# A change to a kernel

A Trainium2 kernel in Tile for eight cores. Each change is traced through the code before it is run; then its result is given, and at the end why.

## The kernel

This version passes the check below. Parts that the changes do not touch are left out, as marked.

~~~python
import concourse.bass as bass
import concourse.tile as tile
from concourse import mybir
from concourse.masks import make_identity
DT = mybir.dt
BF = DT.bfloat16
F32 = DT.float32
AF = mybir.ActivationFunctionType
ALU = mybir.AluOpType
AX = mybir.AxisListType
GROUPS = [list(range(8))]
NT = 2304
HS = 31
RT = 62
NTL = 38
NPAD = RT * NTL
NKP = 4
NQ = 8
PIECES = [(0, 2176), (2176, 2304)]
def input_shard_spec():
    ax = ("core_a", "core_b", "hbm")
    return {
        "x": (("core_b", "hbm"), None, None, None),
        "L0_conv_cos": ("core_a", None, None),
        "L0_conv_sin": ("core_a", None, None),
        "L0_conv_mask": (ax, None, None),
        "L0_conv_bv": (ax,),
        "L0_conv_dw_w": (None, None, None, ax),
        "L0_conv_dw_b": (ax,),
    }
def kernel(tc, ins, outs):
    nc = tc.nc
    pid = nc.partition_id()
    half = pid // 4
# ... lines 35 to 40 left out
    dram = tc.tile_pool(name="dram", bufs=1, space=bass.MemoryType.DRAM)
    dp = dram.__enter__()
    def cct(shape, dtype, name):
        return cp.tile(shape, dtype, name=name)
    ident = cct([128, 128], BF, "ident")
# ... lines 46 to 48 left out
    ones = cct([128, 128], BF, "ones")
# ... lines 50 to 52 left out
    eps5 = cct([128, 1], F32, "eps5")
# ... lines 54 to 78 left out
    G = cct([128, 128], BF, "G")
# ... lines 80 to 91 left out
    sendP = dp.tile([8, 16, NT], BF, name="sendP")
    sendO = [dp.tile([8, 16, n1 - n0], BF, name=f"sendO{j}") for j, (n0, n1) in enumerate(PIECES)]
    sendL = [dp.tile([8, n1 - n0], BF, name=f"sendL{j}") for j, (n0, n1) in enumerate(PIECES)]
    tmpL = dp.tile([8, PIECES[0][1]], BF, name="tmpL")
    loopc = tc.sbuf_pool(name="loopc", bufs=1)
    lc = loopc.__enter__()
    KP = [lc.tile([128, 2, NT], BF, name=f"kp{j}") for j in range(NKP)]
    Q = [lc.tile([128, 2, 2, 32], BF, name=f"q{j}") for j in range(NQ)]
    VA = lc.tile([128, 18, 4, 32], BF, name="va")
    C = lc.tile([128, NT], BF, name="c")
    QXN = (15, NTL - 15)
    QX1 = [lc.tile([128, 2, RT * n], BF, name=f"qx{j}") for j, n in enumerate(QXN)]
    dm = lc.tile([128, 2, 32], BF, name="dm")
    mask = ins["L0_conv_mask"]
    def load_kp(t):
        for h in range(2):
            m0 = t * RT + HS * h
            r = min(HS, NT - m0)
            if r > 0:
                nc.sync.dma_start(out=KP[t % NKP][64 * h + 33:64 * h + 33 + r], in_=mask[0, m0:m0 + r, :].unsqueeze(1).to_broadcast([r, 2, NT]))
    def build_q(t):
        qj = 0 if t < QXN[0] else 1
        o = (t - QXN[0] * qj) * RT
        nc.gpsimd.tensor_mul(Q[t % NQ][:], QX1[qj][:, :, o:o + 32].unsqueeze(2).to_broadcast([128, 2, 2, 32]),
                             dm[:].unsqueeze(1).to_broadcast([128, 2, 2, 32]))
    pro = tc.sbuf_pool(name="pro", bufs=1)
    pp = pro.__enter__()
    sendK, sendQ, sendT = [dp.tile([8, 16, 1152], BF, name=n) for n in ("sendK", "sendQ", "sendT")]
    recvK, recvQ = [dp.tile([128, 1152], BF, name=n) for n in ("recvK", "recvQ")]
    recvT = pp.tile([128, 24, 48], BF, name="recvT")
    recvV = pp.tile([128, 8, 144], BF, name="recvV")
    MS = mybir.EngineType
    with tc.sbuf_pool(name="pro2", bufs=2) as pp2, tc.psum_pool(name="props", bufs=1) as ps:
        xt = pp2.tile([128, 18, 128], BF, name="xt", bufs=1)
        sc2 = pp2.tile([128, 2, 9, 16], BF, name="sc2", bufs=1)
        wall = pp2.tile([128, 3, 128], BF, name="wall", bufs=1)
        brow = pp.tile([1, 2, 128], BF, name="brow")
        bown = pp.tile([1, 2, 16], BF, name="bown")
        dww = pp.tile([25, 16], BF, name="dww")
        xv = xf.rearrange("(p i) c -> p i c", i=18)
        nc.sync.dma_start(out=xt[:, 0:9], in_=xv[:, 0:9])
        nc.scalar.dma_start(out=xt[:, 9:18], in_=xv[:, 9:18])
        for k, nm in enumerate(("L0_conv_cos", "L0_conv_sin")):
            nc.sync.dma_start(out=sc2[:, k], in_=ins[nm][:, :, :].rearrange("h w d -> (h w) d").rearrange("(p i) d -> p i d", i=9))
        nc.sync.dma_start(out=wall[:, 1, :], in_=ins["L0_conv_Wk"][:, :])
        nc.sync.dma_start(out=wall[:, 0, :], in_=ins["L0_conv_Wq"][:, :])
        nc.sync.dma_start(out=brow[:, 1, :], in_=ins["L0_conv_bk"][:].unsqueeze(0))
        nc.sync.dma_start(out=brow[:, 0, :], in_=ins["L0_conv_bq"][:].unsqueeze(0))
        fl = pp.tile([128, 2, 256], BF, name="fl")
        WL = pp2.tile([128, 2, 2, 128], BF, name="WL", bufs=1)
        br4 = pp.tile([1, 2, 2, 128], BF, name="br4")
        BO = pp.tile([1, 2, 8, 16], BF, name="BO")
        gm = pp.tile([128, 128], F32, name="gm")
        VP = pp.tile([128, 53, 52], BF, name="VP")
        dw8 = pp.tile([25, 8, 16], BF, name="dw8")
        mv = pp.tile([128, 2], F32, name="mv")
        xT = pp2.tile([128, NT], BF, name="xT", bufs=1)
        xTv = xT[:].rearrange("c (p i) -> c p i", i=18)
        xn = pp2.tile([128, 1152], BF, name="xn", bufs=1)
        CS = [pp2.tile([128, 128, 9], BF, name=f"CS{k}", bufs=1) for k in range(2)]
        C = [pp2.tile([128, 1152], BF, name=f"C{k}", bufs=1) for k in range(2)]
        VT = pp2.tile([128, 1152], BF, name="VT", bufs=1)
        Vt = pp2.tile([128, 8, 9, 16], BF, name="Vt", bufs=1)
        st = pp2.tile([128, 6, 6], F32, name="st", bufs=1)
        warm0 = pp.tile([1, 1], F32, name="warm0")
        def rot4(dst, src, s, f):
            nc.gpsimd.tensor_scalar(dst[:, s, 0, :], src[:, s, :], f, None, ALU.mult)
            d2 = dst[:, s, 1, :].rearrange("p (i two) -> p i two", two=2)
            s2 = src[:, s, :].rearrange("p (i two) -> p i two", two=2)
            nc.gpsimd.tensor_scalar(d2[:, :, 0], s2[:, :, 1], -f, None, ALU.mult)
            nc.gpsimd.tensor_scalar(d2[:, :, 1], s2[:, :, 0], f, None, ALU.mult)
        with tc.manual_schedule(engines={MS.PE, MS.DVE, MS.Pool, MS.Activation, MS.SP}):
            nc.scalar.activation(warm0[:], eps5[0:1, :], AF.Sqrt)
            nc.vector.memset(fl[:, 0], -1.0)
            nc.vector.memset(fl[:, 1], 1.0)
            for j in range(2):
                nc.vector.tensor_copy(KP[j][:].rearrange("p a (b n) -> p (a b) n", n=256), fl[:, 0:1, :].to_broadcast([128, 18, 256]))
            dsum = pp.tile([128, 2], F32, name="dsum")
            for h in range(2):
                r = slice(64 * h, 64 * h + 32)
                nc.vector.reduce_sum(dsum[r, :], ident[r, r].rearrange("p (b d) -> p b d", d=16), axis=AX.X)
            nc.gpsimd.memset(gm[:], 0.25)
            gmv = gm[:].rearrange("p (g f) -> p g f", f=4)
# ... lines 175 to 178 left out
            nc.gpsimd.dma_start(out=wall[:, 2, :], in_=ins["L0_conv_Wv"][:, :])
            nc.gpsimd.dma_start(out=bown[:, 0, :], in_=ins["L0_conv_bv"][:].unsqueeze(0))
            nc.gpsimd.dma_start(out=bown[:, 1, :], in_=ins["L0_conv_dw_b"][:].unsqueeze(0))
            nc.gpsimd.dma_start(out=dww[:], in_=ins["L0_conv_dw_w"][:, :, :, :].rearrange("a b o c -> (a b o) c"))
            for j in range(NKP):
                load_kp(j)
                if j >= 2:
                    nc.sync.dma_start(out=KP[j][32:128:64], in_=KP[0][32:128:64])
            for g in range(3):
                tp = ps.tile([128, 6, 128], BF, name="tp", tag="tp", bufs=3)
                for i in range(6):
                    nc.tensor.transpose(tp[:, i, :], xt[:, g * 6 + i, :], ident[:])
                for s in range(2):
                    nc.vector.bn_stats(st[:, g * 2 + s, :], tp[:, s * 3:(s + 1) * 3, :].rearrange("c i p -> c (i p)"))
                nc.scalar.copy(xTv[:, :, g * 6:(g + 1) * 6], tp[:].rearrange("c i p -> c p i"))
            nc.vector.bn_aggr(mv[:], st[:].rearrange("p a b -> p (a b)"))
            me = pp.tile([128, 2], F32, name="me")
# ... lines 196 to 198 left out
            gps = ps.tile([128, 2], F32, name="gps", tag="small")
            nc.tensor.matmul(gps[:], lhsT=gm[:], rhs=me[:], start=True, stop=True)
            ga = pp.tile([128, 2], F32, name="ga")
            sc8 = [pp2.tile([128, 9, 8, 16], BF, name=f"sc8{k}", bufs=1) for k in range(2)]
            def table(k):
                for g, n in ((0, 6), (6, 3)):
                    tp = ps.tile([128, 6, 128], BF, name="tp", tag="tp", bufs=3)
                    for i in range(n):
                        nc.tensor.transpose(tp[:, i, :], sc8[k][:, g + i].rearrange("p a d -> p (a d)"), ident[:])
                    nc.scalar.copy(CS[k][:, :, g:g + n], tp[:, 0:n].rearrange("c i p -> c p i"))
            nc.vector.tensor_copy(sc8[0][:], sc2[:, 0].unsqueeze(2).to_broadcast([128, 9, 8, 16]))
            nc.vector.tensor_copy(ga[:], gps[:])
            vr = pp.tile([128, 1], F32, name="vr")
            nc.vector.tensor_mul(vr[:], ga[:, 0:1], ga[:, 0:1])
            nc.vector.tensor_sub(vr[:], ga[:, 1:2], vr[:])
            rs = pp.tile([128, 1], F32, name="rs")
            nc.scalar.activation(rs[:], vr[:], AF.Sqrt, bias=eps5[:])
            nc.vector.tensor_copy(sc8[1][:], sc2[:, 1].unsqueeze(2).to_broadcast([128, 9, 8, 16]))
            table(0)
            nc.vector.reciprocal(rs[:], rs[:])
            nmr = pp.tile([128, 1], F32, name="nmr")
            nc.vector.scalar_tensor_tensor(nmr[:], ga[:, 0:1], -1.0, rs[:], ALU.mult, ALU.mult)
            for c in range(3):
                nc.vector.tensor_scalar(xn[:, c * 384:(c + 1) * 384], xT[:, bass.ds(half * 1152 + c * 384, 384)], rs[:], nmr[:], ALU.mult, ALU.add)
            table(1)
            for s, f in ((1, 0.25), (0, 1.0)):
                rot4(WL[:], wall[:], s, f)
                rot4(br4[:], brow[:], s, f)
            nc.gpsimd.tensor_copy(BO[:], bown[:].unsqueeze(2).to_broadcast([1, 2, 8, 16]))
            bps = ps.tile([128, 6], F32, name="bps", tag="small")
            for k in range(4):
                nc.tensor.matmul(bps[:, k:k + 1], lhsT=br4[:, k // 2, k % 2, :], rhs=ones[0:1, 0:1], start=True, stop=True)
            for k in range(2):
                nc.tensor.matmul(bps[:, 4 + k:5 + k], lhsT=BO[:, k].rearrange("p a b -> p (a b)"), rhs=ones[0:1, 0:1], start=True, stop=True)
            bcol = pp.tile([128, 7], F32, name="bcol")
            nc.scalar.copy(bcol[:, 0:6], bps[:])
            nc.gpsimd.tensor_copy(dw8[:], dww[:].unsqueeze(1).to_broadcast([25, 8, 16]))
            nc.gpsimd.memset(dm[:], 0.0)
            for h in range(2):
                nc.gpsimd.tensor_copy(dm[64 * h + 32:64 * h + 64, :, 0:HS], ident[64 * h + 32:64 * h + 64, 64 * h + 33:64 * h + 64].unsqueeze(1).to_broadcast([32, 2, HS]))
                nc.gpsimd.tensor_copy(dm[64 * h:64 * h + 32, :, 0:HS], dsum[64 * h:64 * h + 32, :].unsqueeze(2).to_broadcast([32, 2, HS]))
            def proj(s, eng):
                for c in range(3):
                    ab = []
                    cs_ = slice(c * 384, (c + 1) * 384)
                    for r in range(2):
                        pj = ps.tile([128, 384], F32, name=f"pj{r}", tag=f"pj{r}", bufs=2)
                        nc.tensor.matmul(pj[:], lhsT=WL[:, s, r, :], rhs=xn[:, cs_], start=True, stop=True)
                        t = pp2.tile([128, 384], F32, name=f"ab{r}", bufs=3)
                        nc.vector.scalar_tensor_tensor(t[:], pj[:], bcol[:, 2 * s + r:2 * s + r + 1], CS[r][:].rearrange("c p i -> c (p i)")[:, cs_], ALU.add, ALU.mult)
                        ab.append(t)
                    eng.tensor_add(C[s][:, cs_], ab[0][:], ab[1][:])
            proj(1, nc.gpsimd)
            nc.sync.dma_start(out=sendK[:].rearrange("s c n -> (s c) n"), in_=C[1][:])
            proj(0, nc.vector)
            nc.scalar.dma_start(out=sendQ[:].rearrange("s c n -> (s c) n"), in_=C[0][:])
            nc.vector.tensor_add(bcol[:, 6:7], bcol[:, 4:5], bcol[:, 5:6])
            for j in range(2):
                nc.vector.tensor_copy(QX1[j][:].rearrange("p a (b n) -> p (a b) n", n=RT), fl[:, 1:2, 0:RT].to_broadcast([128, 2 * QXN[j], RT]))
            for h in range(2):
                nc.vector.memset(QX1[1][64 * h:64 * h + 32, :, NT - HS - RT * QXN[0]:], 0.0)
            nc.vector.memset(fl[:, 0], 0.0)
            nc.vector.tensor_copy(VA[:].rearrange("p a b d -> p (a b d)").rearrange("p (a n) -> p a n", n=256), fl[:, 0:1, :].to_broadcast([128, 9, 256]))
            nc.vector.tensor_copy(VA[:, :, :, 16:17], fl[:, 1, 0:72].rearrange("p (a b o) -> p a b o", b=4, o=1))
            nc.vector.tensor_copy(VP[:], fl[:, 0:1, 0:52].to_broadcast([128, 53, 52]))
            for c in range(3):
                pj = ps.tile([128, 384], F32, name="pvt", tag="pj0", bufs=2)
                nc.tensor.matmul(pj[:], lhsT=wall[:, 2, :], rhs=xn[:, c * 384:(c + 1) * 384], start=True, stop=True)
                nc.scalar.copy(VT[:, c * 384:(c + 1) * 384], pj[:])
                pv = ps.tile([128, 3, 128], F32, name="pvv", tag="pj1", bufs=2)
                for i in range(3):
                    k = c * 3 + i
                    nc.tensor.matmul(pv[:, i, :], lhsT=xn[:, k * 128:(k + 1) * 128], rhs=wall[:, 2, :], start=True, stop=True)
                nc.scalar.copy(Vt[:, :, c * 3:c * 3 + 3, :].rearrange("p s i d -> p i s d"), pv[:].rearrange("p i (s d) -> p i s d", d=16))
            nc.scalar.activation(warm0[:], eps5[0:1, :], AF.Exp)
            nc.scalar.dma_start(out=sendT[:].rearrange("s c n -> (s c) n"), in_=VT[:])
            kv = recvK[:].rearrange("(f q r) n -> q r f n", f=2, q=2)
            qv = recvQ[:].rearrange("(f q r) n -> q r f n", f=2, q=2)
            def spread(j):
                for h in range(2):
                    for p in range(2):
                        nc.sync.dma_start(out=KP[j][64 * h:64 * h + 32, p, :].rearrange("r (f n) -> r f n", f=2), in_=kv[p])
            a2a = "R S c n -> S (R c) n"
            with tc.collective(replica_groups=GROUPS, shared_outs=[recvK[:], recvQ[:], recvV[:], recvT[:]], sems=4) as cc:
                nk = cc.remote_dma_broadcast_einops(recvK[:], sendK[:], remote_sem=cc.sems[0], rearrange=a2a)
                cc.wait_inc(cc.sems[0], nk, acquire=[recvK[:]])
                for j in range(NKP):
                    spread(j)
                nq = cc.remote_dma_broadcast_einops(recvQ[:], sendQ[:], remote_sem=cc.sems[1], rearrange=a2a)
                cc.wait_inc(cc.sems[1], nq, acquire=[recvQ[:]])
                a = RT * QXN[0]
                for h in range(2):
                    for p in range(2):
                        nc.scalar.dma_start(out=QX1[0][64 * h:64 * h + 32, p, :], in_=qv[p, :, 0, HS * h:a + HS * h])
                nv = cc.remote_dma_broadcast_einops(recvV[:], Vt[:].rearrange("p s i d -> p s (i d)"), remote_sem=cc.sems[2], rearrange="R p S f -> S p R f")
                nt = cc.remote_dma_broadcast_einops(recvT[:].rearrange("p a b -> p (a b)"), sendT[:], remote_sem=cc.sems[3], rearrange=a2a)
                for t in range(3):
                    build_q(t)
                cc.wait_inc(cc.sems[2], nv, acquire=[recvV[:]])
                cc.wait_inc(cc.sems[3], nt, acquire=[recvT[:]])
            for f in range(2):
                nc.gpsimd.tensor_copy(VA[:, 9 * f:9 * f + 9, :, 0:16], recvV[:, 4 * f:4 * f + 4, :].rearrange("p b (i d) -> p i b d", d=16))
            for h in range(2):
                for p in range(2):
                    m = 1152 - a - HS * h
                    nc.sync.dma_start(out=QX1[1][64 * h:64 * h + 32, p, 0:m], in_=qv[p, :, 0, a + HS * h:])
                    nc.sync.dma_start(out=QX1[1][64 * h:64 * h + 32, p, m:m + 1152], in_=qv[p, :, 1, :])
            for f in range(2):
                src = recvT[64 * f:64 * f + 64]
                nc.gpsimd.tensor_scalar(VP[0:64, 2 + 24 * f:26 + 24 * f, 2:50], src, bcol[64 * f:64 * f + 64, 4:5], None, ALU.add)
                nc.gpsimd.tensor_scalar(VP[64:128, 1 + 24 * f:25 + 24 * f, 2:50], src, bcol[64 * f:64 * f + 64, 4:5], None, ALU.add)
        wps = ps.tile([128, 32], BF, name="wps", tag="small")
        nc.tensor.transpose(wps[:, 0:25], dw8[:].rearrange("p a d -> p (a d)"), ident[0:25, 0:25])
        dwT = pp.tile([128, 3, 5], F32, name="dwT")
# ... lines 313 to 318 left out
        DG = pp.tile([128, 3, 5, 64], BF, name="DG")
        id2 = pp.tile([128, 64], BF, name="id2")
# ... lines 321 to 325 left out
        LPs = pp.tile([128, 1152], BF, name="LPs")
    def load_weights():
        nc.gpsimd.dma_start(out=wo[:], in_=ins["L0_conv_Wo"][:, :])
        nc.gpsimd.dma_start(out=bor[:], in_=ins["L0_conv_bo"][:].unsqueeze(0).unsqueeze(0).to_broadcast([1, 3, 128]))
        nc.gpsimd.dma_start(out=bvr[:], in_=ins["L1_attn_bv"][:].unsqueeze(0).unsqueeze(0).to_broadcast([1, 3, 128]))
        for k, nm in enumerate(("L1_attn_Wq", "L1_attn_Wk", "L1_attn_Wv")):
            nc.gpsimd.dma_start(out=wqk[:, k, :], in_=ins[nm][:, :])
        for k, nm in enumerate(("L1_attn_bq", "L1_attn_bv", "L1_ffn_gamma", "L1_ffn_beta")):
            nc.gpsimd.dma_start(out=brw[:, k, :], in_=ins[nm][:].unsqueeze(0))
        nc.gpsimd.dma_start(out=W1[:], in_=ins["L1_ffn_W1"][:, :, :].rearrange("e d f -> d e f"))
        nc.gpsimd.dma_start(out=W2[:], in_=ins["L1_ffn_W2"][:, :, :].rearrange("e (k p) d -> p e k d", p=128))
        nc.gpsimd.dma_start(out=b1r[:], in_=ins["L1_ffn_b1"][:, :].rearrange("e (k p) -> (e k) p", p=128))
        nc.gpsimd.dma_start(out=b2r[:], in_=ins["L1_ffn_b2"][:, :].unsqueeze(0))
        nc.gpsimd.dma_start(out=wrb[:], in_=ins["L1_ffn_Wr"][:, :])
        nc.gpsimd.dma_start(out=brb[:], in_=ins["L1_ffn_br"][:].unsqueeze(0))
        nc.gpsimd.dma_start(out=xo[:], in_=xf.rearrange("(i p) c -> p i c", p=128))
        nc.gpsimd.dma_start(out=xoO[:], in_=xf[bass.ds(half * 1152, 1152), :].rearrange("(p i) c -> p i c", i=9))
    def lepe_items(pool):
        out = []
        for q in range(12):
            def conv(q=q):
                pj = pool.tile([128, 2, 48], F32, name="lc", tag="aux")
                for k in range(15):
                    j, kx = divmod(k, 5)
                    for c in range(2):
                        y0 = 24 * c + 2 * q + 2 * j
                        nc.tensor.matmul(pj[64 * c:64 * c + 64], lhsT=DG[:, j, kx, :], rhs=VP[:, y0:y0 + 2, kx:kx + 48], start=k == 0, stop=k == 14)
                nc.scalar.activation(LPs[:, q * 96:(q + 1) * 96], pj[:].rearrange("p a b -> p (a b)"), AF.Identity, bias=bcol[:, 6:7])
            out.append(conv)
        def send():
            for c in range(2):
                for b in range(4):
                    nc.sync.dma_start(out=sendP[b:8:4, :, c * 1152:(c + 1) * 1152].rearrange("s d n -> d s n"),
                                      in_=LPs[64 * c + 16 * b:64 * c + 16 * b + 16, :].unsqueeze(1).to_broadcast([16, 2, 1152]))
            with tc.collective(replica_groups=GROUPS, shared_outs=[LPo[:]], sems=1) as cc:
                (recv,) = cc.sems
                n = cc.remote_dma_broadcast_einops(LPo[:], sendP[:], remote_sem=recv, rearrange="R S c n -> S (R c) n")
                cc.wait_inc(recv, n, acquire=[LPo[:]])
        out.append(send)
        def p_wt():
            tp = pool.tile([128, 2, 128], BF, name="tpw", tag="aux")
            for k in range(2):
                nc.tensor.transpose(tp[:, k, :], wqk[:, k, :], ident[:])
            nc.scalar.copy(wT[:], tp[:])
            nc.gpsimd.tensor_copy(wT0[:], wT[:, 1, 0:1])
            nc.gpsimd.tensor_scalar(wTd[:], wT[:, 1, :], wT0[:], None, ALU.subtract)
            nc.gpsimd.tensor_copy(wr[:], wrb[:])
            nc.gpsimd.tensor_copy(br[:], brb[:])
            nc.gpsimd.tensor_copy(LPoO[:], LPo[:, bass.ds(half * 1152, 1152)].rearrange("c (p i) -> c i p", i=9))
        def p_g():
            gp = pool.tile([128, 132], F32, name="gp", tag="aux")
            nc.tensor.matmul(gp[:, 0:128], lhsT=wT[:, 0, :], rhs=wT[:, 1, :], start=True, stop=True)
            nc.tensor.matmul(gp[:, 128:129], lhsT=brw[:, 0, :], rhs=ones[0:1, 0:1], start=True, stop=True)
            nc.scalar.mul(gneg[:], gp[:, 0:1], -1.0)
            nc.scalar.activation(G[:], gp[:, 0:128], AF.Identity, bias=gneg[:])
            nc.scalar.copy(bqf[:], gp[:, 128:129])
        def p_b():
            bp = pool.tile([128, 4, 128], F32, name="bp", tag="aux")
            nc.tensor.matmul(bp[:, 3, 0:1], lhsT=wTd[:], rhs=bqf[:], start=True, stop=True)
            for k in range(3):
                nc.tensor.matmul(bp[:, k, :], lhsT=ones[0:1, :], rhs=brw[:, k + 1, :], start=True, stop=True)
            nc.scalar.copy(vgb[:], bp[:, 0:3])
            nc.scalar.copy(gcol[:], bp[:, 3, 0:1])
        def p_b1():
            bp = pool.tile([128, 16], BF, name="b1p", tag="aux")
            nc.tensor.transpose(bp[:], b1r[:], ident[0:16, 0:16])
            nc.scalar.copy(b1[:].rearrange("p a b -> p (a b)"), bp[:])
        out += [p_wt, p_g, p_b, p_b1]
        return out
# ... lines 395 to 415 left out
    with tc.sbuf_pool(name="pt", bufs=2) as ptp, tc.sbuf_pool(name="mxp", bufs=4) as mp, \
            tc.psum_pool(name="s1", bufs=2) as s1p, tc.psum_pool(name="stp", bufs=3) as stp, \
            tc.psum_pool(name="auxp", bufs=1) as auxp:
        MX, MR, P_, PV_ = {}, {}, {}, {}
        def nset(t):
            return 2 if t * RT + HS < NT else 1
        def s1_item(t, c):
            w = 512 if c < 4 else 256
            ns = nset(t)
            if c == 0:
                MX[t] = mp.tile([128, 2, 5], F32, name="mx")
            a = s1p.tile([128, 2, 512], F32, name="s1")
# ... lines 428 to 432 left out
            if c == 4:
                MR[t] = mp.tile([128, 2], BF, name="m2")
                nc.vector.reduce_max(MR[t][:, 0:ns], MX[t][:, 0:ns], axis=AX.X)
        def tr_item(t):
            ns = nset(t)
            tr = auxp.tile([2, 4, 128], F32, name="tr", tag="aux")
            nc.tensor.matmul(tr[0:ns], lhsT=MR[t][:, 0:ns], rhs=id4[:], start=True, stop=True)
            mr = mp.tile([2, 128], BF, name="mr")
            nc.scalar.copy(mr[0:ns], tr[0:ns, 0])
            for h in range(ns):
                nc.sync.dma_start(out=Q[t % NQ][64 * h + 32:64 * h + 33].rearrange("o p b n -> o (p b n)"), in_=mr[h:h + 1, :])
        def st_item(t, k):
            ns = nset(t)
            if k == 0:
                P_[t] = ptp.tile([128, 2, 18, 4, 32], BF, name="P")
            nm = 4 if k < 4 else 2
            aa = [stp.tile([128, 4, 4, 32], F32, name="st") for _ in range(ns)]
# ... lines 450 to 459 left out
        def pv_item(t, part):
            ns = nset(t)
            if part == 0:
                PV_[t] = auxp.tile([128, 2, 32], F32, name="pv", tag="aux")
            pv = PV_[t]
            for i in range(9 * part, 9 * part + 9):
                for b in range(4):
                    nc.tensor.matmul(pv[32 * b:32 * b + 32, 0:ns], lhsT=VA[:, i, b, :], rhs=P_[t][:, 0:ns, i, b, :], start=i == 0, stop=i == 17)
            if part == 1:
                nc.scalar.copy(Osb[:, t * RT:t * RT + HS * ns].rearrange("p (s n) -> p s n", s=ns), pv[:, 0:ns, 0:HS])
                if t in PIECE_AT:
                    exchange(PIECE_AT[t])
        PIECE_AT = {-(-n1 // RT) - 1: j for j, (n0, n1) in enumerate(PIECES)}
        LAG = 2
        AHEAD = 5
# ... lines 475 to 477 left out
        with tc.manual_schedule(engines={mybir.EngineType.PE}):
# ... lines 479 to 498 left out
    def ct(shape, dtype, name):
        return lp_.tile(shape, dtype, name=name)
    tnT = ct([128, NT], BF, "tnT")
    VB = ct([128, 18, 130], BF, "VB")
    QP = ct([128, 1152], BF, "QP")
# ... lines 504 to 507 left out
    def ln_rows(pool, src, i0, n, mvv, rr, nm, name, root=False):
        for i in range(i0, i0 + n):
            stt = pool.tile([128, 6], F32, name=name + "st", tag=name + "st", bufs=4)
# ... lines 511 to 522 left out
    AT = ct([128, NT], BF, "AT")
    ATo = ct([128, 9, 128], BF, "ATo")
    with tc.sbuf_pool(name="p2", bufs=1) as pp, tc.psum_pool(name="p2t", bufs=5) as tps, tc.psum_pool(name="p2m", bufs=3) as mmp:
        tn = pp.tile([128, 18, 128], BF, name="tn")
        R1 = pp.tile([8, 128], BF, name="R1")
        mvv = pp.tile([128, 18, 2], F32, name="mvv")
        rr = pp.tile([128, 18], F32, name="rr")
        nm = pp.tile([128, 18], F32, name="nm")
        tt = {}
        def prefill(g):
            tt[g] = tps.tile([128, 3, 128], F32, name="tt")
            nc.tensor.matmul(tt[g][:].rearrange("p a b -> p (a b)"), lhsT=ident[:], rhs=xo[:, g * 3:g * 3 + 3, :].rearrange("p a b -> p (a b)"), start=True, stop=False, skip_group_check=True)
            nc.tensor.matmul(tt[g][:].rearrange("p a b -> p (a b)"), lhsT=ones[0:1, :], rhs=bor[:].rearrange("o a b -> o (a b)"), start=False, stop=False, skip_group_check=True)
            for i in range(3):
                k = g * 3 + i
                nc.tensor.matmul(tt[g][:, i, :], lhsT=LPo[:, k * 128:(k + 1) * 128], rhs=wo[:], start=False, stop=False, skip_group_check=True)
        segs = [(0, 0, 3), (0, 3, 3), (0, 6, 3), (0, 9, 3), (0, 12, 3), (0, 15, 2), (1, 17, 1)]
        def tile_of(k):
            return tt[k // 3][:, k % 3, :]
        def stA(j, k0, nk):
# ... lines 543 to 549 left out
            bc = mmp.tile([128, 384], F32, name="bc", tag="mm")
# ... lines 551 to 554 left out
        def stB(j, k0, nk):
            ln_rows(pp, tile_of, k0, nk, mvv, rr, nm, "l1", root=True)
        def stC(j, k0, nk):
            for k in range(k0, k0 + nk):
                if k % 3 == 1:
                    nc.vector.tensor_scalar(tn[:, k, :], tile_of(k), rr[:, k:k + 1], nm[:, k:k + 1], ALU.mult, ALU.add)
                else:
                    nc.scalar.activation(tn[:, k, :], tile_of(k), AF.Identity, bias=nm[:, k:k + 1], scale=rr[:, k:k + 1])
            tp = mmp.tile([128, 3, 128], BF, name="tp2", tag="mm")
            for i in range(nk):
                nc.tensor.transpose(tp[:, i, :], tn[:, k0 + i, :], ident[:])
            nc.scalar.copy(tnT[:, k0 * 128:(k0 + nk) * 128], tp[:, 0:nk].rearrange("p a b -> p (a b)"))
        def stD(j, k0, nk):
            vp = mmp.tile([128, 3, 128], F32, name="vp", tag="mm")
            for i in range(nk):
                k = k0 + i
                nc.tensor.matmul(vp[:, i, :], lhsT=tnT[:, k * 128:(k + 1) * 128], rhs=wqk[:, 2, :], start=True, stop=True)
            nc.scalar.copy(VB[:, k0:k0 + nk, 0:128], vp[:, 0:nk])
# ... lines 573 to 580 left out
        tnO = pp.tile([128, 9, 128], BF, name="tnO")
        nc.vector.tensor_copy(tnO[:], tnT[:, bass.ds(half * 1152, 1152)].rearrange("c (p i) -> c i p", i=9))
        for g in range(3):
            qp_ = mmp.tile([128, 384], F32, name="qp", tag="mm")
# ... lines 585 to 594 left out
    with tc.sbuf_pool(name="p3", bufs=2) as pp, tc.psum_pool(name="p3s1", bufs=3) as s1p, \
            tc.psum_pool(name="p3st", bufs=3) as stp, tc.psum_pool(name="p3pv", bufs=1) as pvp, tc.psum_pool(name="p3m", bufs=1) as mmp:
        mv2 = pp.tile([128, 9, 2], F32, name="mv2", bufs=1)
        rr2 = pp.tile([128, 9], F32, name="rr2", bufs=1)
        nm2 = pp.tile([128, 9], F32, name="nm2", bufs=1)
        M_, P3, PV3 = {}, {}, {}
        def max_items(g):
            out = []
            M_[g] = pp.tile([128, 3, 5], F32, name="m")
            m = M_[g]
            def big(j, c):
                a = s1p.tile([128, 512], F32, name="a", tag="a")
                nc.tensor.matmul(a[:], lhsT=QP[:, (g * 3 + j) * 128:(g * 3 + j + 1) * 128], rhs=tnT[:, c * 512:(c + 1) * 512], start=True, stop=True)
                nc.vector.reduce_max(m[:, j, c:c + 1], a[:], axis=AX.X)
            def rest(js):
                a = s1p.tile([128, 2, 256], F32, name="a", tag="a")
                for e, j in enumerate(js):
                    nc.tensor.matmul(a[:, e, :], lhsT=QP[:, (g * 3 + j) * 128:(g * 3 + j + 1) * 128], rhs=tnT[:, 2048:2304], start=True, stop=True)
                nc.vector.reduce_max(m[:, js[0]:js[-1] + 1, 4], a[:, 0:len(js), :], axis=AX.X)
# ... lines 614 to 619 left out
        def t2o_item(g):
            tp = mmp.tile([128, 3, 128], F32, name="to", tag="m")
            tpf = tp[:].rearrange("p a b -> p (a b)")
            nc.tensor.matmul(tpf, lhsT=ident[:], rhs=xoO[:, g * 3:g * 3 + 3, :].rearrange("p a b -> p (a b)"), start=True, stop=False, skip_group_check=True)
            nc.tensor.matmul(tpf, lhsT=ones[0:1, :], rhs=bor[:].rearrange("o a b -> o (a b)"), start=False, stop=False, skip_group_check=True)
            nc.tensor.matmul(tpf, lhsT=ones[0:1, :], rhs=bvr[:].rearrange("o a b -> o (a b)"), start=False, stop=False, skip_group_check=True)
            for i in range(3):
                k = g * 3 + i
                nc.tensor.matmul(tp[:, i, :], lhsT=ATo[:, k, :], rhs=wo[:], start=False, stop=False, skip_group_check=True)
                nc.tensor.matmul(tp[:, i, :], lhsT=LPoO[:, k, :], rhs=wo[:], start=False, stop=i == 2, skip_group_check=True)
            nc.scalar.copy(T2o[:, g * 3:g * 3 + 3, :], tp[:])
        def max_row(g):
            m2 = pp.tile([128, 3], BF, name="m2")
            nc.vector.reduce_max(m2[:], M_[g][:], axis=AX.X)
            mr = mmp.tile([1, 3, 128], F32, name="mr", tag="m")
            for j in range(3):
                nc.tensor.matmul(mr[:, j, :], lhsT=m2[:, j:j + 1], rhs=ident[:], start=True, stop=True)
            nc.scalar.copy(QP[0:1, g * 384:(g + 1) * 384], mr[:].rearrange("o a b -> o (a b)"))
        def st3(g, i):
            if i == 0:
                P3[g] = pp.tile([128, 18, 384], BF, name="P")
            st = stp.tile([128, 384], F32, name="st")
            nc.tensor.matmul(st[:], lhsT=tnT[:, i * 128:(i + 1) * 128], rhs=QP[:, g * 384:(g + 1) * 384], start=True, stop=True)
            nc.scalar.activation(P3[g][:, i, :], st[:], AF.Exp)
        def pv3(g, i):
            if i == 0:
                PV3[g] = pvp.tile([128, 3, 130], F32, name="pv")
            pv = PV3[g]
            for j in range(3):
                nc.tensor.matmul(pv[:, j, 0:129], lhsT=P3[g][:, i, j * 128:(j + 1) * 128], rhs=VB[:, i, 0:129],
                                 start=(i == 0 and j == 0), stop=i == 17, skip_group_check=True)
        def fin3(g):
            pv = PV3[g]
            rl = pp.tile([128, 3, 1], F32, name="rl")
            nc.vector.reciprocal(rl[:], pv[:, :, 128:129])
            for j in range(3):
                k = g * 3 + j
                nc.vector.scalar_tensor_tensor(T2o[:, k, :], pv[:, j, 0:128], rl[:, j, :], T2o[:, k, :], ALU.mult, ALU.add)
            ln_rows(pp, lambda i: T2o[:, i, :], g * 3, 3, mv2, rr2, nm2, "l2")
            for k in range(g * 3, g * 3 + 3):
                nc.scalar.activation(ub[:, k, :], T2o[:, k, :], AF.Identity, bias=nm2[:, k:k + 1], scale=rr2[:, k:k + 1])
                nc.vector.tensor_scalar(u[:, k, :], T2o[:, k, :], rr2[:, k:k + 1], nm2[:, k:k + 1], ALU.mult, ALU.add)
        def tr3(g):
            tp = mmp.tile([128, 3, 128], BF, name="tp3", tag="m")
            for i in range(3):
                nc.tensor.transpose(tp[:, i, :], ub[:, g * 3 + i, :], ident[:])
            nc.vector.tensor_copy(uT[:, g * 384:(g + 1) * 384], tp[:].rearrange("p a b -> p (a b)"))
        with tc.manual_schedule(engines={mybir.EngineType.PE}):
# ... lines 668 to 686 left out
            sp = mmp.tile([128, 1], F32, name="sp", tag="m")
# ... lines 688 to 695 left out
    with tc.sbuf_pool(name="p4", bufs=1) as pp, tc.psum_pool(name="p4ps", bufs=2) as ps:
        nc.gpsimd.tensor_add(T2o[:], T2o[:], vgb[:, 2:3, :].to_broadcast([128, 9, 128]))
        m5 = pp.tile([128, 5], F32, name="m5")
        s2 = sall[:].rearrange("p (h b) o -> p b (h o)", h=2)
# ... lines 700 to 702 left out
        lp = ps.tile([5, 8], F32, name="lp", tag="mm")
        nc.tensor.matmul(lp[:], lhsT=m5[:], rhs=wr[:], start=True, stop=False)
        nc.tensor.matmul(lp[:], lhsT=onesf[0:1, 0:5], rhs=br[:], start=False, stop=True)
        def softmax(src, np_, w, name, scale=None):
            mxx = pp.tile([np_, 1], F32, name=name + "m")
            nc.vector.tensor_reduce(mxx[:], src, op=ALU.max, axis=AX.X, negate=True)
            e = pp.tile([np_, w], F32, name=name + "e")
            s = pp.tile([np_, 1], F32, name=name + "s")
            nc.scalar.activation(e[:], src, AF.Exp, bias=mxx[:], accum_out=s[:])
            nc.vector.reciprocal(s[:], s[:])
            nc.vector.tensor_scalar_mul(e[:], e[:], s[:])
            return e
        sel = pp.tile([5, 2], F32, name="sel")
# ... lines 716 to 718 left out
        rp = ps.tile([1, 2, 8], F32, name="rp", tag="mm")
        for k in range(2):
            nc.tensor.matmul(rp[:, k, :], lhsT=sel[:, k:k + 1], rhs=rw[:], start=True, stop=True)
        sc = pp.tile([1, 8], F32, name="sc")
# ... lines 723 to 726 left out
        mv8 = pp.tile([1, 8], F32, name="mv8")
        mi8 = pp.tile([1, 8], DT.uint32, name="mi8")
        nc.vector.max_with_indices(mv8[:], mi8[:], rw2[:])
        nmx = pp.tile([1, 1], F32, name="nmx")
        nc.vector.tensor_scalar_mul(nmx[:], mv8[:, 0:1], -1.0)
        tw = pp.tile([1, 2], F32, name="tw")
        tws = pp.tile([1, 1], F32, name="tws")
        nc.scalar.activation(tw[:], mv8[:, 0:2], AF.Exp, bias=nmx[:], accum_out=tws[:])
        warm = pp.tile([1, 1], F32, name="warm")
        nc.scalar.activation(warm[:], tws[:], AF.Gelu)
        W1s = pp.tile([128, 2, 256], BF, name="W1s")
        W2s = pp.tile([128, 2, 2, 128], BF, name="W2s")
        b1s = pp.tile([128, 2, 2], F32, name="b1s")
        b2t = pp.tile([1, 2, 128], F32, name="b2t")
        b2s = pp.tile([1, 128], BF, name="b2s")
        twb = pp.tile([128, 2], F32, name="twb")
# ... lines 743 to 750 left out
        wp = ps.tile([128, 2], F32, name="wp", tag="mm")
# ... lines 752 to 757 left out
        HT = pp.tile([128, 4, 1152], BF, name="HT")
        R = pp.tile([128, 9, 128], F32, name="R")
        mv3 = pp.tile([128, 9, 2], F32, name="mv3")
        rr3 = pp.tile([128, 9], F32, name="rr3")
        Z = pp.tile([128, 9, 128], F32, name="Z")
        CH = [(0, 3), (3, 3), (6, 3)]
        mine = [pp.tile([128, n, 128], BF, name=f"mine{g}") for g, (k0, n) in enumerate(CH)]
        every = [pp.tile([128, 8, n * 128], BF, name=f"every{g}") for g, (k0, n) in enumerate(CH)]
        def hidden(g):
            for f in range(4):
                hp = ps.tile([128, 384], F32, name="hp", tag="hp", bufs=4)
                nc.tensor.matmul(hp[:], lhsT=W1s[:, f // 2, (f % 2) * 128:(f % 2 + 1) * 128], rhs=uT[:, g * 384:(g + 1) * 384], start=True, stop=True)
                nc.scalar.activation(HT[:, f, g * 384:(g + 1) * 384], hp[:], AF.Gelu, bias=b1s[:, f // 2, f % 2:f % 2 + 1])
        YP = {}
        def second(g):
            YP[g] = ps.tile([128, 3, 128], F32, name="yp", tag="yp", bufs=2)
            for i in range(3):
                k = g * 3 + i
                for f in range(4):
                    nc.tensor.matmul(YP[g][:, i, :], lhsT=HT[:, f, k * 128:(k + 1) * 128], rhs=W2s[:, f // 2, f % 2, :], start=f == 0, stop=False)
                nc.tensor.matmul(YP[g][:, i, :], lhsT=ones[0:1, :], rhs=b2s[:], start=False, stop=True)
        def norm(g):
            k0, n = CH[g]
            gs = slice(k0, k0 + n)
            nc.vector.tensor_add(R[:, gs, :], YP[g][:], u[:, gs, :])
            ln_rows(pp, lambda i: R[:, i, :], k0, n, mv3, rr3, None, "l3", root=True)
            for k in range(k0, k0 + n):
                nc.vector.scalar_tensor_tensor(Z[:, k, :], R[:, k, :], mv3[:, k, 0:1], vgb[:, 1, :], ALU.subtract, ALU.mult)
                nc.vector.scalar_tensor_tensor(mine[g][:, k - k0, :], Z[:, k, :], rr3[:, k:k + 1], T2o[:, k, :], ALU.mult, ALU.add)
# ... lines 787 to 789 left out
            def bcast(g):
                ns.append(cc.remote_dma_broadcast_einops(every[g][:], mine[g][:].rearrange("p a b -> p (a b)"), remote_sem=cc.sems[g], repeat="R p f -> S p R f"))
# ... lines 792 to 810 left out
~~~

## The check

Each version is built for the chip and then run in the instruction-level simulator with its race detector on. The run must end, and the outputs must be finite and agree with the reference within bounds. A version can fail by a data race, a semaphore race, a deadlock, NaN or inf, wrong values, a read of memory that it has not written, or a refusal by the build. The simulator fills memory that was never written with NaN and refuses most reads of bytes that still belong to an earlier tile. Tile gives a tile its slot at its first write; tiles of one tag take their slots in the order in which the code first writes them, while other ready work may be reordered; a deadlock over slots is found when the kernel is built.

## Change 1, to the kernel above

~~~diff
--- before.py
+++ after.py
@@ -130,16 +130,16 @@
         dww = pp.tile([25, 16], BF, name="dww")
         xv = xf.rearrange("(p i) c -> p i c", i=18)
         nc.sync.dma_start(out=xt[:, 0:9], in_=xv[:, 0:9])
-        nc.scalar.dma_start(out=xt[:, 9:18], in_=xv[:, 9:18])
         for k, nm in enumerate(("L0_conv_cos", "L0_conv_sin")):
-            nc.sync.dma_start(out=sc2[:, k], in_=ins[nm][:, :, :].rearrange("h w d -> (h w) d").rearrange("(p i) d -> p i d", i=9))
+            nc.scalar.dma_start(out=sc2[:, k], in_=ins[nm][:, :, :].rearrange("h w d -> (h w) d").rearrange("(p i) d -> p i d", i=9))
+        nc.sync.dma_start(out=xt[:, 9:18], in_=xv[:, 9:18])
         nc.sync.dma_start(out=wall[:, 1, :], in_=ins["L0_conv_Wk"][:, :])
         nc.sync.dma_start(out=wall[:, 0, :], in_=ins["L0_conv_Wq"][:, :])
         nc.sync.dma_start(out=brow[:, 1, :], in_=ins["L0_conv_bk"][:].unsqueeze(0))
         nc.sync.dma_start(out=brow[:, 0, :], in_=ins["L0_conv_bq"][:].unsqueeze(0))
         fl = pp.tile([128, 2, 256], BF, name="fl")
-        WL = pp2.tile([128, 2, 2, 128], BF, name="WL", bufs=1)
-        br4 = pp.tile([1, 2, 2, 128], BF, name="br4")
+        WL = pp2.tile([128, 2, 128], BF, name="WL", bufs=1)
+        br4 = pp.tile([1, 2, 128], BF, name="br4")
         BO = pp.tile([1, 2, 8, 16], BF, name="BO")
         gm = pp.tile([128, 128], F32, name="gm")
         VP = pp.tile([128, 53, 52], BF, name="VP")
@@ -153,13 +153,13 @@
         VT = pp2.tile([128, 1152], BF, name="VT", bufs=1)
         Vt = pp2.tile([128, 8, 9, 16], BF, name="Vt", bufs=1)
         st = pp2.tile([128, 6, 6], F32, name="st", bufs=1)
+        warm1 = pp.tile([1, 1], BF, name="warm1")
         warm0 = pp.tile([1, 1], F32, name="warm0")
-        def rot4(dst, src, s, f):
-            nc.gpsimd.tensor_scalar(dst[:, s, 0, :], src[:, s, :], f, None, ALU.mult)
-            d2 = dst[:, s, 1, :].rearrange("p (i two) -> p i two", two=2)
-            s2 = src[:, s, :].rearrange("p (i two) -> p i two", two=2)
-            nc.gpsimd.tensor_scalar(d2[:, :, 0], s2[:, :, 1], -f, None, ALU.mult)
-            nc.gpsimd.tensor_scalar(d2[:, :, 1], s2[:, :, 0], f, None, ALU.mult)
+        def rot(dst, src):
+            d2 = dst.rearrange("p s (i two) -> p s i two", two=2)
+            s2 = src.rearrange("p s (i two) -> p s i two", two=2)
+            nc.gpsimd.tensor_scalar(d2[:, :, :, 0], s2[:, :, :, 1], -1.0, None, ALU.mult)
+            nc.gpsimd.tensor_copy(d2[:, :, :, 1], s2[:, :, :, 0])
         with tc.manual_schedule(engines={MS.PE, MS.DVE, MS.Pool, MS.Activation, MS.SP}):
             nc.scalar.activation(warm0[:], eps5[0:1, :], AF.Sqrt)
             nc.vector.memset(fl[:, 0], -1.0)
@@ -167,15 +167,20 @@
             for j in range(2):
                 nc.vector.tensor_copy(KP[j][:].rearrange("p a (b n) -> p (a b) n", n=256), fl[:, 0:1, :].to_broadcast([128, 18, 256]))
             dsum = pp.tile([128, 2], F32, name="dsum")
+            nc.vector.memset(dsum[:], 0.0)
             for h in range(2):
                 r = slice(64 * h, 64 * h + 32)
                 nc.vector.reduce_sum(dsum[r, :], ident[r, r].rearrange("p (b d) -> p b d", d=16), axis=AX.X)
+            nc.vector.tensor_scalar_mul(dsum[:], dsum[:], 0.25)
+            nc.vector.tensor_copy(warm1[:], fl[0:1, 0, bass.ds(half, 1)])
             nc.gpsimd.memset(gm[:], 0.25)
             gmv = gm[:].rearrange("p (g f) -> p g f", f=4)
             nc.gpsimd.affine_select(out=gmv, in_=gmv, compare_op=ALU.is_ge, fill=0.0, base=0,
                                     pattern=[[-4, 32], [0, 4]], channel_multiplier=1)
             nc.gpsimd.affine_select(out=gmv, in_=gmv, compare_op=ALU.is_ge, fill=0.0, base=3,
                                     pattern=[[4, 32], [0, 4]], channel_multiplier=-1)
+            rot(WL[:], wall[:, 0:2, :])
+            rot(br4[:], brow[:])
             nc.gpsimd.dma_start(out=wall[:, 2, :], in_=ins["L0_conv_Wv"][:, :])
             nc.gpsimd.dma_start(out=bown[:, 0, :], in_=ins["L0_conv_bv"][:].unsqueeze(0))
             nc.gpsimd.dma_start(out=bown[:, 1, :], in_=ins["L0_conv_dw_b"][:].unsqueeze(0))
@@ -184,6 +189,9 @@
                 load_kp(j)
                 if j >= 2:
                     nc.sync.dma_start(out=KP[j][32:128:64], in_=KP[0][32:128:64])
+            sc8 = [pp2.tile([128, 9, 8, 16], BF, name=f"sc8{k}", bufs=1) for k in range(2)]
+            for k in range(2):
+                nc.scalar.copy(sc8[k][:], sc2[:, k].unsqueeze(2).to_broadcast([128, 9, 8, 16]))
             for g in range(3):
                 tp = ps.tile([128, 6, 128], BF, name="tp", tag="tp", bufs=3)
                 for i in range(6):
@@ -192,6 +200,12 @@
                     nc.vector.bn_stats(st[:, g * 2 + s, :], tp[:, s * 3:(s + 1) * 3, :].rearrange("c i p -> c (i p)"))
                 nc.scalar.copy(xTv[:, :, g * 6:(g + 1) * 6], tp[:].rearrange("c i p -> c p i"))
             nc.vector.bn_aggr(mv[:], st[:].rearrange("p a b -> p (a b)"))
+            bps = ps.tile([128, 4], F32, name="bps", tag="small")
+            for k in range(4):
+                src = brow if k % 2 == 0 else br4
+                nc.tensor.matmul(bps[:, k:k + 1], lhsT=src[:, k // 2, :], rhs=ones[0:1, 0:1], start=True, stop=True)
+            bcol = pp.tile([128, 7], F32, name="bcol")
+            nc.scalar.copy(bcol[:, 0:4], bps[:])
             me = pp.tile([128, 2], F32, name="me")
             nc.vector.tensor_mul(me[:, 1:2], mv[:, 0:1], mv[:, 0:1])
             nc.vector.tensor_copy(me[:, 0:1], mv[:, 0:1])
@@ -199,21 +213,18 @@
             gps = ps.tile([128, 2], F32, name="gps", tag="small")
             nc.tensor.matmul(gps[:], lhsT=gm[:], rhs=me[:], start=True, stop=True)
             ga = pp.tile([128, 2], F32, name="ga")
-            sc8 = [pp2.tile([128, 9, 8, 16], BF, name=f"sc8{k}", bufs=1) for k in range(2)]
             def table(k):
                 for g, n in ((0, 6), (6, 3)):
                     tp = ps.tile([128, 6, 128], BF, name="tp", tag="tp", bufs=3)
                     for i in range(n):
                         nc.tensor.transpose(tp[:, i, :], sc8[k][:, g + i].rearrange("p a d -> p (a d)"), ident[:])
                     nc.scalar.copy(CS[k][:, :, g:g + n], tp[:, 0:n].rearrange("c i p -> c p i"))
-            nc.vector.tensor_copy(sc8[0][:], sc2[:, 0].unsqueeze(2).to_broadcast([128, 9, 8, 16]))
             nc.vector.tensor_copy(ga[:], gps[:])
             vr = pp.tile([128, 1], F32, name="vr")
             nc.vector.tensor_mul(vr[:], ga[:, 0:1], ga[:, 0:1])
             nc.vector.tensor_sub(vr[:], ga[:, 1:2], vr[:])
             rs = pp.tile([128, 1], F32, name="rs")
             nc.scalar.activation(rs[:], vr[:], AF.Sqrt, bias=eps5[:])
-            nc.vector.tensor_copy(sc8[1][:], sc2[:, 1].unsqueeze(2).to_broadcast([128, 9, 8, 16]))
             table(0)
             nc.vector.reciprocal(rs[:], rs[:])
             nmr = pp.tile([128, 1], F32, name="nmr")
@@ -221,57 +232,23 @@
             for c in range(3):
                 nc.vector.tensor_scalar(xn[:, c * 384:(c + 1) * 384], xT[:, bass.ds(half * 1152 + c * 384, 384)], rs[:], nmr[:], ALU.mult, ALU.add)
             table(1)
-            for s, f in ((1, 0.25), (0, 1.0)):
-                rot4(WL[:], wall[:], s, f)
-                rot4(br4[:], brow[:], s, f)
             nc.gpsimd.tensor_copy(BO[:], bown[:].unsqueeze(2).to_broadcast([1, 2, 8, 16]))
-            bps = ps.tile([128, 6], F32, name="bps", tag="small")
-            for k in range(4):
-                nc.tensor.matmul(bps[:, k:k + 1], lhsT=br4[:, k // 2, k % 2, :], rhs=ones[0:1, 0:1], start=True, stop=True)
-            for k in range(2):
-                nc.tensor.matmul(bps[:, 4 + k:5 + k], lhsT=BO[:, k].rearrange("p a b -> p (a b)"), rhs=ones[0:1, 0:1], start=True, stop=True)
-            bcol = pp.tile([128, 7], F32, name="bcol")
-            nc.scalar.copy(bcol[:, 0:6], bps[:])
             nc.gpsimd.tensor_copy(dw8[:], dww[:].unsqueeze(1).to_broadcast([25, 8, 16]))
             nc.gpsimd.memset(dm[:], 0.0)
             for h in range(2):
                 nc.gpsimd.tensor_copy(dm[64 * h + 32:64 * h + 64, :, 0:HS], ident[64 * h + 32:64 * h + 64, 64 * h + 33:64 * h + 64].unsqueeze(1).to_broadcast([32, 2, HS]))
                 nc.gpsimd.tensor_copy(dm[64 * h:64 * h + 32, :, 0:HS], dsum[64 * h:64 * h + 32, :].unsqueeze(2).to_broadcast([32, 2, HS]))
-            def proj(s, eng):
+            def proj(s, engs):
                 for c in range(3):
                     ab = []
                     cs_ = slice(c * 384, (c + 1) * 384)
                     for r in range(2):
                         pj = ps.tile([128, 384], F32, name=f"pj{r}", tag=f"pj{r}", bufs=2)
-                        nc.tensor.matmul(pj[:], lhsT=WL[:, s, r, :], rhs=xn[:, cs_], start=True, stop=True)
+                        nc.tensor.matmul(pj[:], lhsT=wall[:, s, :] if r == 0 else WL[:, s, :], rhs=xn[:, cs_], start=True, stop=True)
                         t = pp2.tile([128, 384], F32, name=f"ab{r}", bufs=3)
                         nc.vector.scalar_tensor_tensor(t[:], pj[:], bcol[:, 2 * s + r:2 * s + r + 1], CS[r][:].rearrange("c p i -> c (p i)")[:, cs_], ALU.add, ALU.mult)
                         ab.append(t)
-                    eng.tensor_add(C[s][:, cs_], ab[0][:], ab[1][:])
-            proj(1, nc.gpsimd)
-            nc.sync.dma_start(out=sendK[:].rearrange("s c n -> (s c) n"), in_=C[1][:])
-            proj(0, nc.vector)
-            nc.scalar.dma_start(out=sendQ[:].rearrange("s c n -> (s c) n"), in_=C[0][:])
-            nc.vector.tensor_add(bcol[:, 6:7], bcol[:, 4:5], bcol[:, 5:6])
-            for j in range(2):
-                nc.vector.tensor_copy(QX1[j][:].rearrange("p a (b n) -> p (a b) n", n=RT), fl[:, 1:2, 0:RT].to_broadcast([128, 2 * QXN[j], RT]))
-            for h in range(2):
-                nc.vector.memset(QX1[1][64 * h:64 * h + 32, :, NT - HS - RT * QXN[0]:], 0.0)
-            nc.vector.memset(fl[:, 0], 0.0)
-            nc.vector.tensor_copy(VA[:].rearrange("p a b d -> p (a b d)").rearrange("p (a n) -> p a n", n=256), fl[:, 0:1, :].to_broadcast([128, 9, 256]))
-            nc.vector.tensor_copy(VA[:, :, :, 16:17], fl[:, 1, 0:72].rearrange("p (a b o) -> p a b o", b=4, o=1))
-            nc.vector.tensor_copy(VP[:], fl[:, 0:1, 0:52].to_broadcast([128, 53, 52]))
-            for c in range(3):
-                pj = ps.tile([128, 384], F32, name="pvt", tag="pj0", bufs=2)
-                nc.tensor.matmul(pj[:], lhsT=wall[:, 2, :], rhs=xn[:, c * 384:(c + 1) * 384], start=True, stop=True)
-                nc.scalar.copy(VT[:, c * 384:(c + 1) * 384], pj[:])
-                pv = ps.tile([128, 3, 128], F32, name="pvv", tag="pj1", bufs=2)
-                for i in range(3):
-                    k = c * 3 + i
-                    nc.tensor.matmul(pv[:, i, :], lhsT=xn[:, k * 128:(k + 1) * 128], rhs=wall[:, 2, :], start=True, stop=True)
-                nc.scalar.copy(Vt[:, :, c * 3:c * 3 + 3, :].rearrange("p s i d -> p i s d"), pv[:].rearrange("p i (s d) -> p i s d", d=16))
-            nc.scalar.activation(warm0[:], eps5[0:1, :], AF.Exp)
-            nc.scalar.dma_start(out=sendT[:].rearrange("s c n -> (s c) n"), in_=VT[:])
+                    engs[c].tensor_add(C[s][:, cs_], ab[0][:], ab[1][:])
             kv = recvK[:].rearrange("(f q r) n -> q r f n", f=2, q=2)
             qv = recvQ[:].rearrange("(f q r) n -> q r f n", f=2, q=2)
             def spread(j):
@@ -279,14 +256,37 @@
                     for p in range(2):
                         nc.sync.dma_start(out=KP[j][64 * h:64 * h + 32, p, :].rearrange("r (f n) -> r f n", f=2), in_=kv[p])
             a2a = "R S c n -> S (R c) n"
+            a = RT * QXN[0]
             with tc.collective(replica_groups=GROUPS, shared_outs=[recvK[:], recvQ[:], recvV[:], recvT[:]], sems=4) as cc:
+                proj(1, (nc.gpsimd, nc.gpsimd, nc.vector))
+                nc.sync.dma_start(out=sendK[:].rearrange("s c n -> (s c) n"), in_=C[1][:])
                 nk = cc.remote_dma_broadcast_einops(recvK[:], sendK[:], remote_sem=cc.sems[0], rearrange=a2a)
+                proj(0, (nc.vector,) * 3)
+                nc.scalar.dma_start(out=sendQ[:].rearrange("s c n -> (s c) n"), in_=C[0][:])
                 cc.wait_inc(cc.sems[0], nk, acquire=[recvK[:]])
                 for j in range(NKP):
                     spread(j)
                 nq = cc.remote_dma_broadcast_einops(recvQ[:], sendQ[:], remote_sem=cc.sems[1], rearrange=a2a)
+                for j in range(2):
+                    nc.vector.tensor_copy(QX1[j][:].rearrange("p a (b n) -> p (a b) n", n=RT), fl[:, 1:2, 0:RT].to_broadcast([128, 2 * QXN[j], RT]))
+                for h in range(2):
+                    nc.vector.memset(QX1[1][64 * h:64 * h + 32, :, NT - HS - RT * QXN[0]:], 0.0)
+                nc.vector.memset(fl[:, 0], 0.0)
+                nc.vector.tensor_copy(VA[:].rearrange("p a b d -> p (a b d)").rearrange("p (a n) -> p a n", n=256), fl[:, 0:1, :].to_broadcast([128, 9, 256]))
+                nc.vector.tensor_copy(VA[:, :, :, 16:17], fl[:, 1, 0:72].rearrange("p (a b o) -> p a b o", b=4, o=1))
+                nc.vector.tensor_copy(VP[:], fl[:, 0:1, 0:52].to_broadcast([128, 53, 52]))
+                for c in range(3):
+                    pj = ps.tile([128, 384], F32, name="pvt", tag="pj0", bufs=2)
+                    nc.tensor.matmul(pj[:], lhsT=wall[:, 2, :], rhs=xn[:, c * 384:(c + 1) * 384], start=True, stop=True)
+                    nc.scalar.copy(VT[:, c * 384:(c + 1) * 384], pj[:])
+                    pv = ps.tile([128, 3, 128], F32, name="pvv", tag="pj1", bufs=2)
+                    for i in range(3):
+                        k = c * 3 + i
+                        nc.tensor.matmul(pv[:, i, :], lhsT=xn[:, k * 128:(k + 1) * 128], rhs=wall[:, 2, :], start=True, stop=True)
+                    nc.scalar.copy(Vt[:, :, c * 3:c * 3 + 3, :].rearrange("p s i d -> p i s d"), pv[:].rearrange("p i (s d) -> p i s d", d=16))
+                nc.scalar.activation(warm0[:], eps5[0:1, :], AF.Exp)
+                nc.scalar.dma_start(out=sendT[:].rearrange("s c n -> (s c) n"), in_=VT[:])
                 cc.wait_inc(cc.sems[1], nq, acquire=[recvQ[:]])
-                a = RT * QXN[0]
                 for h in range(2):
                     for p in range(2):
                         nc.scalar.dma_start(out=QX1[0][64 * h:64 * h + 32, p, :], in_=qv[p, :, 0, HS * h:a + HS * h])
@@ -296,6 +296,11 @@
                     build_q(t)
                 cc.wait_inc(cc.sems[2], nv, acquire=[recvV[:]])
                 cc.wait_inc(cc.sems[3], nt, acquire=[recvT[:]])
+            bps2 = ps.tile([128, 2], F32, name="bps2", tag="small")
+            for k in range(2):
+                nc.tensor.matmul(bps2[:, k:k + 1], lhsT=BO[:, k].rearrange("p a b -> p (a b)"), rhs=ones[0:1, 0:1], start=True, stop=True)
+            nc.scalar.copy(bcol[:, 4:6], bps2[:])
+            nc.scalar.activation(bcol[:, 6:7], bcol[:, 4:5], AF.Identity, bias=bcol[:, 5:6])
             for f in range(2):
                 nc.gpsimd.tensor_copy(VA[:, 9 * f:9 * f + 9, :, 0:16], recvV[:, 4 * f:4 * f + 4, :].rearrange("p b (i d) -> p i b d", d=16))
             for h in range(2):
@@ -475,7 +480,7 @@
         for t in range(3, AHEAD):
             build_q(t)
         lep = lepe_items(auxp)
-        with tc.manual_schedule(engines={mybir.EngineType.PE}):
+        with tc.manual_schedule(engines={mybir.EngineType.PE, mybir.EngineType.Pool}):
             for t in range(NTL + LAG + 1):
                 if t == 3:
                     load_weights()
~~~

### Trace

**Step 1. Hunks in order.**
- Loads: `sc2` moves to the ACT queue, `xt[:, 9:18]` to SP. `WL` becomes [128,2,128] and `br4` [1,2,128].
- `rot4` becomes `rot`: only the rotated copy, unscaled, for both projections at once. New tile `warm1`.
- `dsum` gets a memset and a multiply by 0.25; `warm1` reads `fl` at offset `half`; `rot` runs early on Pool.
- `sc8` is filled early by ACT. `bps` shrinks to 4 columns and moves before `gps`, tag "small". `bcol` is allocated there.
- The late rotations, the 6-column `bps` and the DVE add of column 6 go. `proj` uses `wall` for r=0 and takes an engine per chunk.
- The collective opens before `proj(1)`; projections, fills and V work go inside it.
- `bps2` (tag "small") fills `bcol` 4:6 after the collective; ACT makes column 6.
- The attention loop's manual order gains Pool.

**Step 2. Load queues.** Do the moved loads still precede their readers? `xt` is read by the transposes of g=1 (i 9..11) and g=2; `sc2` by `nc.scalar.copy(sc8[k][:], ...)`. Both tiles are written by those DMAs under the same names, and Tile makes each reader wait. The DMAs are plain copies without cast, so SP and ACT may issue them.

**Step 3. Rotation.** `d2[...,0] = -s2[...,1]` and `d2[...,1] = s2[...,0]` keep the former signs. Shapes: [128,2,64] from `wall[:, 0:2, :]`, and [1,2,64] from `brow`. All operands are in SBUF, legal for GpSimd. The inputs come from SP DMAs already written in the code before `rot`. `wall[:, 2]` is loaded by a Pool DMA issued after `rot`; its bytes are disjoint and its readers come in the V block.

**Step 4. Is the 0.25 lost?** Formerly slot s=1 (K), weight and bias, had f=0.25. Now K is unscaled and `dsum` is 0.25 where `ident` summed to 1. `dm[64h:64h+32]` copies `dsum`, and `build_q` multiplies the q rows of `QX1` by `dm`. So q·(0.25) meets k·(1): the same product, and a power of two costs no bf16 mantissa. Mask rows of `dm` come from `ident`, still 1. Row 64h+32 of `dm` has `ident[64h+32, 64h+33:...]`, zero; the same row of `Q` is later overwritten with the max by `tr_item`; that row is not scaled. The max must come from the scaled product; `s1_item` and `st_item` are partly left out, so their operands are not seen. The printed fact is that only `Q` carries the batch selection, and `tr_item` writes its max row into `Q`.

The in-place `dsum` multiply covers 128 rows. Rows 32..63 and 96..127 were formerly unwritten, but `nc.vector.memset(dsum[:], 0.0)` now writes them first. Closed there. The Vector RAW hazard the Trainium skill warns of on one engine is covered by Tile's semaphores.

**Step 5. `warm1`.** `half` is `pid // 4`, 0 or 1 for eight cores. `fl[0:1, 0, bass.ds(half, 1)]` reads column 0 or 1, both -1.0 from `memset(fl[:, 0], -1.0)`. In bounds and written; nobody reads `warm1`. The later zeroing of `fl[:, 0]` is on DVE, after it.

**Step 6. Bias columns.** k=0: `brow` q → column 0; k=1: `br4` q → 1; k=2: `brow` k → 2; k=3: `br4` k → 3. `proj` reads `2*s+r`: the same mapping. The four matmuls each start a group in one bank. Does a later start spoil an earlier column? The Trainium skill's PSUM page says `first_mm` clears bits, not data, and nothing accumulates here, so the four results stay. Columns 4..6 of `bcol` are unwritten until `bps2`; the readers are the `VP` ops (4:5) and `conv` (6:7), both after `nc.scalar.copy(bcol[:, 4:6], bps2[:])` and the Identity. Identity gives column 4 + column 5, the removed DVE sum.

**Step 7. Tag "small", one buffer.** First writes: `bps`, `gps`, `bps2`, `wps`. `gps` waits for ACT's `bcol` copy. ACT before that: warm Sqrt, two `sc8` copies (need only `sc2`), three `xTv` copies (need PE transposes, earlier on PE). `bps` on PE needs `br4` from Pool, which needs DMAs and the `gm` ops. None of these needs `gps`. `bps2` waits for `ga`, a DVE read long past; `wps` waits for the `bps2` copy. No cycle. Banks: tp 3, small 1, pj0 2, pj1 2, eight in all, unchanged.

**Step 8. `sc8` on ACT and `tp`.** The `tp` first writes are g=0,1,2, then the tables: the fourth waits for `bn_stats` and the copy of g=0, both earlier in each engine's order. `sc8` is complete before `table(0)` on ACT and reaches PE by dependency.

**Step 9. `proj` engines.** proj(1): chunks 0, 1 added on Pool, 2 on DVE. Each `ab` has bufs=3; the chunks of proj(1) take the three slots, so proj(0) chunk 0 waits for one of their adds, at worst one of Pool's. Pool has before that `BO`, `dw8`, `dm` and whatever the collective's entry puts on it. Those need early DMAs and `dsum`, not proj(0). `C[1]` is whole before the `sendK` DMA, three disjoint 384-column writes. r=0 takes `wall[:, s, :]`, a legal bf16 [128,128] stationary.

**Step 10. The collective.** Sequence: sendK → nk → wait sems[0] → spread → nq → wait sems[1] → QX1[0] → nv, nt → builds → waits 2, 3. Is one semaphore met by another's increments? Each transfer keeps its own: 0..3, with counts nk, nq, nv, nt. `sendQ` is written before nq; `Vt` and `sendT` before nv and nt. Could a core wait at sems[0] for work it holds back? Its own nk is issued before its wait, and needs proj(1); all cores run the same order. ACT order is sendQ, `VT`/`Vt` copies, Exp, sendT, then the QX1 loads, as before. DVE fills `QX1` before the q DMAs overwrite rows; `VA` and `VP` fills precede Pool's data writes. What entry itself waits for is not printed; ordinary compute already stood inside.

**Step 11. Pool in program order for attention.** Can Pool stall on something behind itself? Pool's work: `load_weights` at t=3, `build_q`, `p_wt` casts, and any collective instructions it carries. `send` precedes `p_wt` in `lepe_items`; its data come from PE convs and ACT, earlier items. The wait follows this core's own send, so eight equal orders advance. PE was already in code order, so Pool and PE agree with one serial order. PIECE_AT is 35 (2176) and 37 (2304). Lines 479 to 498 and `exchange` are unseen, so interleaving there is not settled further. No printed Pool instruction needs a later one.

**Step 12. Weighing.** No fault was found. The riskiest new access is the late `bcol[:, 4:7]`, closed by `nc.scalar.copy(bcol[:, 4:6], bps2[:])` and the Identity before every reader; next the moved scale, closed by `tensor_scalar_mul(dsum[:], dsum[:], 0.25)`. Residual doubt lies in Pool's fixed order with the unseen exchange and in compute within the longer collective. The forecast is a pass.

Verdict before the run: it passes the check (chance of passing: 84 in 100).

### Result

The version passed the check.

## Why change 1 passed

A near version was refused by the build:

~~~text
AssertionError: matmul: the stationary operand (lhsT) lowers to [[288, 128], [0, 8], [1, 16]], which must be a [K, M] pattern with exactly one free dimension (got 3 dims including the partition dim); slice or rearrange lhsT so its free dims merge (the compiler back end: "RHS AP can only have one free dimension")
~~~

From that version to this one:

~~~diff
--- before.py
+++ after.py
@@ -131,7 +131,7 @@
         xv = xf.rearrange("(p i) c -> p i c", i=18)
         nc.sync.dma_start(out=xt[:, 0:9], in_=xv[:, 0:9])
-        nc.scalar.dma_start(out=xt[:, 9:18], in_=xv[:, 9:18])
         for k, nm in enumerate(("L0_conv_cos", "L0_conv_sin")):
-            nc.sync.dma_start(out=sc2[:, k], in_=ins[nm][:, :, :].rearrange("h w d -> (h w) d").rearrange("(p i) d -> p i d", i=9))
+            nc.scalar.dma_start(out=sc2[:, k], in_=ins[nm][:, :, :].rearrange("h w d -> (h w) d").rearrange("(p i) d -> p i d", i=9))
+        nc.sync.dma_start(out=xt[:, 9:18], in_=xv[:, 9:18])
         nc.sync.dma_start(out=wall[:, 1, :], in_=ins["L0_conv_Wk"][:, :])
         nc.sync.dma_start(out=wall[:, 0, :], in_=ins["L0_conv_Wq"][:, :])
@@ -190,4 +190,7 @@
                 if j >= 2:
                     nc.sync.dma_start(out=KP[j][32:128:64], in_=KP[0][32:128:64])
+            sc8 = [pp2.tile([128, 9, 8, 16], BF, name=f"sc8{k}", bufs=1) for k in range(2)]
+            for k in range(2):
+                nc.scalar.copy(sc8[k][:], sc2[:, k].unsqueeze(2).to_broadcast([128, 9, 8, 16]))
             for g in range(3):
                 tp = ps.tile([128, 6, 128], BF, name="tp", tag="tp", bufs=3)
@@ -212,9 +215,9 @@
             ga = pp.tile([128, 2], F32, name="ga")
             def table(k):
-                for g in range(3):
-                    tp = ps.tile([128, 3, 128], F32, name="tf", tag="tp", bufs=3)
-                    for i in range(3):
-                        nc.tensor.matmul(tp[:, i, :], lhsT=sc2[:, k, g * 3 + i, :].unsqueeze(1).to_broadcast([128, 8, 16]), rhs=ident[:], start=True, stop=True)
-                    nc.scalar.copy(CS[k][:, :, g * 3:g * 3 + 3], tp[:].rearrange("c i p -> c p i"))
+                for g, n in ((0, 6), (6, 3)):
+                    tp = ps.tile([128, 6, 128], BF, name="tp", tag="tp", bufs=3)
+                    for i in range(n):
+                        nc.tensor.transpose(tp[:, i, :], sc8[k][:, g + i].rearrange("p a d -> p (a d)"), ident[:])
+                    nc.scalar.copy(CS[k][:, :, g:g + n], tp[:, 0:n].rearrange("c i p -> c p i"))
             nc.vector.tensor_copy(ga[:], gps[:])
             vr = pp.tile([128, 1], F32, name="vr")
~~~

The near version fails in `table(k)`. It hands the PE `lhsT=sc2[:, k, g * 3 + i, :].unsqueeze(1).to_broadcast([128, 8, 16])`. That broadcast lowers to `[[288, 128], [0, 8], [1, 16]]`: 288 elements is one partition row of `sc2` (2·9·16), and the step-0 dim of 8 cannot merge with the step-1 dim of 16. The rule comes from the message: a stationary operand is [K, M] with exactly one free dimension.

The passing version writes the eight copies out first, in `nc.scalar.copy(sc8[k][:], sc2[:, k].unsqueeze(2).to_broadcast([128, 9, 8, 16]))`; there the broadcast is an ACT input. The transposes then take `sc8[k][:, g + i].rearrange("p a d -> p (a d)")`: steps 16 and 1 merge into 128 contiguous elements. The kernel before the change also had `sc8`, filled by DVE; the change moves that fill to ACT, ahead of the `xTv` copies.

The other stationary operands that the change adds or moves also keep one free dimension: `wall[:, s, :]`, `WL[:, s, :]`, `src[:, k // 2, :]`, `wall[:, 2, :]`, `xn[:, k * 128:(k + 1) * 128]`, and `BO[:, k].rearrange("p a b -> p (a b)")`. The 0.25 taken from K returns through `nc.vector.tensor_scalar_mul(dsum[:], dsum[:], 0.25)`, and the late columns of `bcol` are written before `VP` and `conv` read them.

The trace in hindsight. The forecast was right. Step 8 covers the deciding place, but checks only order and slots for `sc8`, not the shape of the operand; step 9 calls only `wall[:, s, :]` a legal stationary.

Steps 10 and 11 are false where they treat `wait_inc` as an executed wait: "Could a core wait at sems[0] for work it holds back?" and "The wait follows this core's own send, so eight equal orders advance". By default it executes nothing and holds no engine; that core's later accesses to the acquired buffer (`recvK`, `LPo`), and the end of the kernel, wait for the count. The first accesses that wait are the `spread` DMAs for `recvK`, and among the printed Pool instructions the `LPoO` copy in `p_wt` for `LPo`.

Step 4's max product and step 11's interleaving rested on left-out lines. The pass settles both for the simulator, as well as compute inside the longer collective; chip behaviour is not run.

To carry over. When a matmul's stationary operand is built from a broadcast or a slice, lower it by hand and check that its free dims merge into one; a step-0 dim beside a step-1 dim, like the 8 beside the 16 here, does not merge, and in this kernel it was written out first.
